# A change to a kernel

A Trainium2 kernel in raw Bass. Each change is traced through the code before it is run; then its result is given, and at the end why.

## The inputs

From the reference program:

~~~python
kernel_name = 'mk_early_fusion_d1_tok_img768_r4_8e5db4'
~~~

The reference program's inputs, by name, type and shape:

~~~text
x: float32 [2, 3, 64, 64]
txt: float32 [2, 32, 192]
L0_tok_W0: float32 [64, 48]
L0_tok_b0: float32 [64]
L0_tok_W1: float32 [64, 192]
L0_tok_b1: float32 [64]
L0_tok_W2: float32 [64, 768]
L0_tok_b2: float32 [64]
L0_tok_Wf: float32 [192, 192]
L0_tok_bf: float32 [192]
L0_tok_idx0: int32 [4096]
L0_tok_idx1: int32 [1024]
L0_tok_idx2: int32 [256]
L0_attn_qkv_w: float32 [192, 576]
L0_attn_qkv_b: float32 [576]
L0_attn_proj_w: float32 [192, 192]
L0_attn_proj_b: float32 [192]
L0_attn_fc1_w: float32 [192, 768]
L0_attn_fc1_b: float32 [768]
L0_attn_fc2_w: float32 [768, 192]
L0_attn_fc2_b: float32 [192]
L0_attn_ln1_w: float32 [192]
L0_attn_ln1_b: float32 [192]
L0_attn_ln2_w: float32 [192]
L0_attn_ln2_b: float32 [192]
L0_ffn_gate_w: float32 [32, 192]
L0_ffn_W1: float32 [32, 192, 512]
L0_ffn_b1: float32 [32, 512]
L0_ffn_W2: float32 [32, 512, 512]
L0_ffn_b2: float32 [32, 512]
L0_ffn_W3: float32 [32, 512, 64]
L0_ffn_b3: float32 [32, 64]
L0_ffn_Wl: float32 [32, 64, 192]
L0_ffn_bl: float32 [32, 192]
~~~

## The kernel

This version passes the check below. Parts that the changes do not touch are left out, as marked.

~~~python
from contextlib import ExitStack
import concourse.bass as bass
from concourse import mybir
ALU = mybir.AluOpType
ACT = mybir.ActivationFunctionType
AX_X = mybir.AxisListType.X
F32 = mybir.dt.float32
BF16 = mybir.dt.bfloat16
I32 = mybir.dt.int32
U32 = mybir.dt.uint32
NBATCH, CH, IMG = 2, 3, 64
TXT = 32
EMB = 64
D = 192
NIMG = IMG * IMG // 16
NTOK = NIMG + TXT
HEAD = 16
HID = 768
E = 32
EHID, BOT = 512, 64
LEVELS = ((1, 5, 6), (2, 3, 24), (4, 1, 96))
TC = 96
NC = NBATCH * NTOK // TC
CPB = NTOK // TC
NT = NBATCH * NTOK
DH = D // 2
HPH = D // 2 // 16
SLOTS = 128
GROUP = 32
LOAD_DMAS = 6
LANES = SLOTS // GROUP
MAXB = (2 * NT + E * (GROUP - 1)) // GROUP // LANES + 1
SHARED = 11520
EARLY = 6
WBUF = EARLY + LANES - 1
W1_AT, W2_AT, W3_AT, WL_AT, EXPERT_N = 0, 2 * 512, 6 * 512, 6 * 512 + 256, 6 * 512 + 256 + 192
ARENA = (WBUF + LANES) * EXPERT_N
NUMBER, ACTIVE, SPENT = range(3)
X2_SP = 4
NQ = 42
GROUPS = [(4 * g, min(4, NQ - 4 * g)) for g in range(11)]
PAIRS = [(2 * i, 0 if i < 16 else 1 if i < 20 else 2) for i in range(21)]
def dram_views(a):
    x = a["x"]
    v = {}
    v["x0"] = x.rearrange("b c y (h w) -> (y h) (b c) w", h=2)
    v["x1"] = x.rearrange("b c (p i) (h w) -> h p (b c) i w", i=2, h=4)
    v["x2"] = x.rearrange("b c (p i) (h w) -> h p (b c) i w", i=4, h=8)
    v["i0"] = a["L0_tok_idx0"].rearrange("(t p g) -> p t g", t=2, p=128)
    v["i1"] = a["L0_tok_idx1"].rearrange("(p k) -> p k", k=8)
    v["i2"] = a["L0_tok_idx2"].rearrange("(p k) -> p k", k=2)
    return v
def column(ap):
    return ap.rearrange("(n o) -> n o", o=1)
def row(ap):
    return ap.rearrange("(o n) -> o n", o=1)
def fusion_kernel(nc, a, out):
    rows = nc.dram_tensor("expert_rows", [(MAXB + 3) * SLOTS, D], F32, kind="Internal").ap()
    dv = dram_views(a)
    out_chunks = out.rearrange("b (c p) d -> (b c) p d", p=TC)
    with ExitStack() as ctx:
        def sb(name, shape, dt=F32):
            return ctx.enter_context(nc.sbuf_tensor(name, shape, dt))
        def sem(name):
            return ctx.enter_context(nc.semaphore(name))
        arena = sb("arena", [128, ARENA])
        shared = arena[:, EARLY * EXPERT_N:]
        room = ARENA - EARLY * EXPERT_N
        def carver(start=0, end=SHARED):
            at = [start]
            def carve(name, shape):
                n = 1
                for k in shape[1:]:
                    n *= k
                at[0] += n
                assert at[0] <= end, name
                v = shared[0:shape[0], at[0] - n:at[0]]
                if len(shape) == 3:
                    return v.rearrange("p (a b) -> p a b", b=shape[2])
                return v.rearrange("p (a b c) -> p a b c", b=shape[2], c=shape[3]) if len(shape) == 4 else v
            return carve
        early, late, attn = carver(), carver(NC * D), carver(3 * NC * D)
        before_blocks = carver(SHARED, room)
        routing = carver(3 * NC * D + 6 * NT)
        until_w3 = carver((WBUF - EARLY) * EXPERT_N + W3_AT * LANES, room)
        bank = [ctx.enter_context(nc.psum_tensor(f"bank{i}", [128, 512], F32)) for i in range(8)]
        ident = sb("ident", [128, 128]); ident_bf = sb("ident_bf", [128, 128], BF16)
        iota_slot = sb("iota_slot", [128, E])
        iota_lo = iota_slot[:, 0:32]
        neg_part = sb("neg_part", [128, 1])
        ones = sb("ones", [128, 128]); earlier = sb("earlier", [TC, TC]); heads = before_blocks("heads", [DH, DH])
        minus_half = sb("minus_half", [128, NC])
        hat1 = early("hat1", [128, NBATCH, NIMG]); hat2 = before_blocks("hat2", [32, NBATCH, NIMG])
        hat_t = early("hat_t", [128, NBATCH, NIMG])
        off1 = sb("off1", [128, NBATCH]); off2 = sb("off2", [32, NBATCH])
        x0 = early("x0", [128, 6, 32]); x1 = early("x1", [128, 6, 2, 16]); x2 = early("x2", [128, 6, 4, 8])
        x1r = early("x1r", [128, 24, 8]); x2r = early("x2r", [128, 96, 2])
        idx = sb("idx", [128, NQ], I32); hi_i = sb("hi_i", [128, NQ], I32); lo_i = sb("lo_i", [128, NQ], I32)
        hi_bf = sb("hi_bf", [128, NQ], BF16); lo_f = sb("lo_f", [128, NQ])
        lo_mask = [early("lo_mask0", [128, 32, 32]), early("lo_mask1", [128, 8, 8]), early("lo_mask2", [128, 2, 2])]
        hot_t = early("hot_t", [128, 2, 512]); hot = early("hot", [128, 2, 512])
        picked = early("picked", [128, 2, 384])
        feat = [early("feat0", [128, 2, 32 * 3]), early("feat1", [128, 2, 8 * 12]), early("feat2", [128, 2, 2 * 48])]
        w0 = early("w0", [EMB, 48]); w1 = early("w1", [EMB, 192]); w2 = early("w2", [EMB, 768])
        wf = early("wf", [DH, 2, D]); gate = early("gate", [E, D])
        eb = before_blocks("eb", [3 * E, EHID + BOT]); eb_rest = before_blocks("eb_rest", [3 * E, EHID + BOT])
        w2T = early("w2T", [96, 8, EMB]); w0T = before_blocks("w0T", [48, EMB]); w1T = before_blocks("w1T", [96, 2, EMB])
        wfT = before_blocks("wfT", [EMB, 3, D]); gateT = sb("gateT", [DH, 2, E])
        tb = sb("tb", [EMB, 3]); bf_bc = before_blocks("bf_bc", [TC, D])
        f0T = early("f0T", [48, 512]); f12T = early("f12T", [96, 4, 128])
        y0T = early("y0T", [EMB + 32, 512]); y1T = before_blocks("y1T", [EMB, 128]); y2T = before_blocks("y2T", [EMB, 32])
        g1 = before_blocks("g1", [128, D]); w0g2 = before_blocks("w0g2", [EMB + 32, D])
        h3 = sb("h3", [TC, NC, D]); x2t = late("x2t", [TC, NC, D]); xT = late("xT", [DH + 1, 2, NT])
        h1T = late("h1T", [128, 6, NT])
        h = before_blocks("h", [TC, NC, D]); an_room = sb("an_room", [128, NC * D]); norm_room = sb("norm_room", [128, NC * D])
        an = an_room[0:TC, :].rearrange("p (c d) -> p c d", c=NC); norm = norm_room[0:TC, :].rearrange("p (c d) -> p c d", c=NC)
        stats = sb("stats", [TC, NC, 6]); mv = sb("mv", [TC, NC, 2])
        var_e = sb("var_e", [TC, NC]); r1 = sb("r1", [TC, NC]); r2 = sb("r2", [TC, NC]); r12 = sb("r12", [TC, NC])
        rt = sb("rt", [TC, NC])
        qT = attn("qT", [DH, 2, NT]); oT = attn("oT", [DH + 1, 2, NT])
        qe = attn("qe", [DH, 2, NTOK]); ke = attn("ke", [TC, 2, D])
        kt = attn("kt", [TC, NC, D]); vt = attn("vt", [TC, NC, 2, DH + 1])
        kvx = attn("kvx", [DH, 4, DH + HPH]); ksum = sb("ksum", [DH, 4])
        ot = attn("ot", [TC, 2, D]); rz = sb("rz", [TC, NC, 2, HPH])
        qkv_w = before_blocks("qkv_w", [DH + 1, 2, 3 * D]); proj_w = before_blocks("proj_w", [DH + 1, 2, D])
        fc1_w = before_blocks("fc1_w", [DH, 2, HID]); fc2_w = before_blocks("fc2_w", [128, 6, D])
        fc1_b = sb("fc1_b", [128, 6]); fc2_bc = before_blocks("fc2_bc", [TC, D])
        lnw = sb("lnw", [DH, 4, 2])
        sc = routing("sc", [TC, NC, E]); sm = sb("sm", [TC, NC]); top = sb("top", [TC, NC, 8])
        topi = sb("topi", [TC, NC, 8], U32); topf = sb("topf", [TC, NC, 2]); tw = sb("tw", [TC, NC, 2])
        tws = sb("tws", [TC, NC]); oneh = routing("oneh", [TC, 2, NC, E]); sel = routing("sel", [TC, NC, E])
        pre = routing("pre", [TC, NC, E]); rank = routing("rank", [TC, NC, E])
        place = routing("place", [TC, NC, E]); placed = routing("placed", [TC, 2, NC, E])
        dest_f = sb("dest_f", [TC, NC, 2]); dest = sb("dest", [TC, NC, 2], I32)
        blk_i = routing("blk_i", [TC, E]).bitcast(I32); blk = routing("blk", [TC, 2, E])
        cum = routing("cum", [TC, 2, 2, E]); before = routing("before", [TC, 2, E]); due = routing("due", [TC, E]); takes = routing("takes", [TC, E]); row_0 = routing("row_0", [TC, E])
        part = sb("part", [128, 1]); facts = routing("facts", [TC, 3, E]); fact = sb("fact", [TC, 3])
        first_loads = sb("first_loads", [TC, E]); past = routing("past", [TC, E]); owner = sb("owner", [TC, 3, E]); owner_T = sb("owner_T", [3 * E, TC], BF16)
        lap = routing("lap", [1, 3, TC])
        slot_row = until_w3("slot_row", [TC, 2 * SLOTS]); hot_slot = until_w3("hot_slot", [TC, NC, 2 * SLOTS])
        number_of = sb("number_of", [1, TC], I32); slot_of = sb("slot_of", [1, TC + LANES], I32); load_of = sb("load_of", [1, TC, 2], I32); total = sb("total", [1, 3], I32); total_f = sb("total_f", [1, 1])
        ring = arena[:, 0:WBUF * EXPERT_N].rearrange("p (s n) -> p s n", n=EXPERT_N)
        work = arena[:, WBUF * EXPERT_N:]
        work_w1 = work[0:DH + 1, 0:LANES * 1024].rearrange("p (j k f) -> p j k f", j=LANES, k=2)
        work_w2 = work[:, LANES * 1024:LANES * 3072].rearrange("p (j k f) -> p j k f", j=LANES, k=4)
        work_w3 = work[:, LANES * 3072:LANES * 3328].rearrange("p (j k f) -> p j k f", j=LANES, k=4)
        work_wl = work[0:BOT + 1, LANES * 3328:LANES * EXPERT_N].rearrange("p (j f) -> p j f", j=LANES)
        gelu_of_one = sb("gelu_of_one", [1, 1])
        zero = before_blocks("zero", [SLOTS, D])
# ... lines 150 to 166 left out
        s_st = sem("stats_ready"); s_r = sem("rstd_ready"); s_n = sem("normed"); s_nT = sem("normed_turned")
# ... lines 168 to 171 left out
        s_pr = sem("proj_done"); s_x2r = sem("x2_ready"); s_base = sem("base_ready")
# ... lines 173 to 184 left out
        s_zd = sem("zeros_stored"); s_yfree = sem("block_y_free"); s_b2 = sem("block_biases_done"); s_own = sem("block_owners_ready"); s_eb = sem("biases_split"); s_bl = sem("biases_loaded")
# ... lines 186 to 193 left out
        def slots(which, at, n):
            _, found = nc.values_load_multi_w_load_instructions(
                slot_of[0:1, bass.ds(at, n)], [which], min_val=0, max_val=WBUF - 1,
                skip_runtime_bounds_check_because="a load's number modulo the length of the ring, worked out by ring_slot")
            return found
        def weights_number(eng, at):
            return eng.value_load(number_of[0:1, bass.ds(at + LANES - 1, 1)], min_val=1, max_val=E)
        def await_weights(eng, number):
            eng.wait_ge(s_kl, number)
            eng.nop(nofuse=True)
        def blocks(eng):
            return eng.value_load(total[0:1, 0:1], min_val=2 * NT // SLOTS, max_val=MAXB)
        def blocks_but(eng, n):
            return eng.value_load(total[0:1, n:n + 1], min_val=2 * NT // SLOTS - n, max_val=MAXB - n)
        def chained(eng, s):
            count = [0]
            def link(ins):
                count[0] += 1
                ins.then_inc(s, 1)
                eng.wait_ge(s, count[0])
            def count_up(ins):
                count[0] += 1
                ins.then_inc(s, 1)
                return count[0]
            return link, count_up
        def load_expert(sp, e, s, loaded):
            def at(name):
                return a[name][bass.ds(e, 1)]
            def into(p0, p1, at, n):
                return ring[p0:p1, bass.ds(s, 1), at:at + n]
            sp.dma_start(into(0, DH, W1_AT, 2 * EHID), at("L0_ffn_W1").rearrange("o (p k) h -> p o (k h)", k=2)).then_inc(loaded, 16)
            sp.dma_start(into(DH, DH + 1, W1_AT, 2 * EHID).rearrange("p o (k f) -> p (o k) f", k=2),
                         at("L0_ffn_b1").unsqueeze(1).to_broadcast([1, 2, EHID])).then_inc(loaded, 16)
            sp.dma_start(into(0, 128, W2_AT, 4 * EHID), at("L0_ffn_W2").rearrange("o (p k) h -> p o (k h)", k=4)).then_inc(loaded, 16)
            sp.dma_start(into(0, 128, W3_AT, 4 * BOT), at("L0_ffn_W3").rearrange("o (p k) h -> p o (k h)", k=4)).then_inc(loaded, 16)
            sp.dma_start(into(0, BOT, WL_AT, D), at("L0_ffn_Wl").rearrange("o p h -> p o h")).then_inc(loaded, 16)
            sp.dma_start(into(BOT, BOT + 1, WL_AT, D), at("L0_ffn_bl").unsqueeze(1)).then_inc(loaded, 16)
        @block.sync
        def _(sp):
# ... lines 233 to 244 left out
            sp.dma_start(rows.rearrange("(k p) d -> p k d", p=SLOTS),
                         zero[:, :].unsqueeze(1).to_broadcast([SLOTS, MAXB + 3, D])).then_inc(s_zd, 16)
            sp.wait_ge(s_tw, 16 * 9)
            sp.wait_ge(s_aw, 16 * 6)
            sp.wait_ge(s_mw, 16 * 6)
            def tell_loaded(k):
                sp.wait_ge(s_ld[k % 2], (k // 2 + 1) * 16 * LOAD_DMAS)
                sp.nop(nofuse=True).then_inc(s_kl, 1)
            def next_pair(k):
                _, found = nc.values_load_multi_w_load_instructions(
                    load_of[0:1, k:k + 2, :].rearrange("p o t -> p (o t)"), [mybir.EngineType.SP], min_val=0, max_val=E - 1)
                return found[0:2], found[2:4]
            for k in range(EARLY):
                load_expert(sp, k, k, s_ld[k % 2])
                if k:
                    tell_loaded(k - 1)
            tell_loaded(EARLY - 1)
            sp.wait_ge(s_zd, 16)
            sp.wait_ge(s_sched, 1)
            pair = next_pair(EARLY)
            for k in range(EARLY, E):
                expert, spent = pair[k % 2]
                sp.wait_ge(s_wlc, spent)
                sp.nop(nofuse=True)
                load_expert(sp, expert, k % WBUF, s_ld[k % 2])
                if k % 2 == 1 and k + 1 < E:
                    pair = next_pair(k + 1)
                if k > EARLY:
                    tell_loaded(k - 1)
            tell_loaded(E - 1)
            for c in range(NC):
                sp.wait_ge(s_fin, c + 1)
                sp.dma_start(out_chunks[c], an[:, c, :]).then_inc(s_out, 16)
            sp.wait_ge(s_out, 16 * NC)
        @block.gpsimd
        def _(pool):
# ... lines 281 to 293 left out
            pool.iota(off2[:, :], [[16, NBATCH]], base=0, channel_multiplier=-1,
                      allow_small_or_imprecise_dtypes=True).then_inc(s_off, 1)
            pool.memset(ones[:, :], 1.0).then_inc(s_cst, 1)
            pool.memset(minus_half[:, :], -0.5).then_inc(s_cst, 1)
            link(pool.memset(earlier[:, :], 1.0))
# ... lines 299 to 316 left out
            for i in range(3):
                pool.dma_start(tb[:, i:i + 1], column(a[f"L0_tok_b{i}"])).then_inc(s_tw, 16)
            pool.dma_start(bf_bc[:, :], row(a["L0_tok_bf"]).to_broadcast([TC, D])).then_inc(s_tw, 16)
            for b in range(NBATCH):
                pool.dma_start(h[TC - TXT:TC, CPB * b + CPB - 1, :], a["txt"][b]).then_inc(s_txt, 16)
# ... lines 322 to 331 left out
            def rstd(to, variance, eps, b):
                c = slice(CPB * b, CPB * (b + 1))
                link(pool.tensor_scalar(var_e[:, c], variance[:, c], eps, None, ALU.add))
                return pool.tensor_tensor(to[:, c], var_e[:, c], minus_half[0:TC, c], ALU.pow)
# ... lines 336 to 358 left out
            pool.tensor_copy(eb_bf[2 * E:3 * E, :], eb_rest[2 * E:3 * E, :]).then_inc(s_eb, 1)
            pool.wait_ge(s_eb, 1)
            pool.wait_ge(s_mw, 16 * 6)
            for c in range(NC):
                link(pool.tensor_tensor(base[:, c, :], h[:, c, :], x2t[:, c, :], ALU.add))
                pool.tensor_tensor(base[:, c, :], base[:, c, :], fc2_bc[:, :], ALU.add).then_inc(s_base, 1)
            for b in range(NBATCH):
                pool.wait_ge(s_st, 2 * NBATCH + b + 1)
                rstd(r1, mv[:, :, 1], 1e-5, b).then_inc(s_r, 1)
            pool.iota(slot_row[:, :], [[1, 2 * SLOTS]], base=SLOTS, channel_multiplier=0,
                      allow_small_or_imprecise_dtypes=True).then_inc(s_row, 1)
            def scatter_tokens(chunks):
                for c in chunks:
                    for k in range(2):
                        pool.indirect_dma_start(out=rows[:, :], out_offset=bass.IndirectOffsetOnAxis(ap=dest[:, c, k:k + 1], axis=0),
                                                in_=norm[:, c, :], in_offset=None).then_inc(s_sc, 16)
            def spread_owners(b1, at):
                pool.wait_ge(s_b2, b1)
                pool.nop(nofuse=True)
                pool.tensor_copy(own[:, :, :], owner_T[:, bass.ds(at, LANES)].unsqueeze(2).to_broadcast([3 * E, LANES, GROUP])).then_inc(s_own, 1)
            def fetch_wl(b1, at):
                found = slots(mybir.EngineType.Pool, at, LANES)
# ... lines 381 to 389 left out
                                           ring[0:BOT + 1, bass.ds(found[j], 1), WL_AT:WL_AT + D].rearrange("p o f -> p (o f)"))
                ins.then_inc(s_wlc, 1)
            def store_block(b1):
                pool.wait_ge(s_by, b1 + 1)
                pool.nop(nofuse=True)
                pool.dma_start(rows[bass.ds(b1 * SLOTS, SLOTS), :], by[:, :]).then_inc(s_ys, 16)
            pool.nop(nofuse=True).then_inc(s_yfree, 1)
            pool.nop(nofuse=True).then_inc(s_wlc, 1)
            pool.wait_ge(s_dest, 1)
            pool.wait_ge(s_zd, 16)
            scatter_tokens(range(NC - 2))
            pool.wait_ge(s_sched, 1)
            pool.wait_ge(s_own_c, 1)
            spread_owners(1, 0)
            scatter_tokens(range(NC - 2, NC))
            nb = blocks(pool)
            pool.wait_ge(s_xt, 2)
            fetch_wl(1, 0)
            spread_owners(2, LANES)
# ... lines 409 to 411 left out
            def free_y(stored):
                pool.wait_ge(s_ys, stored * 16)
                pool.nop(nofuse=True).then_inc(s_yfree, 1)
# ... lines 415 to 432 left out
        def _(dve):
# ... lines 434 to 441 left out
            link(dve.tensor_copy(lo_f[:, :], lo_i[:, :]))
            dve.wait_ge(s_id, 3)
            for l, (at, n) in enumerate(((0, 32), (32, 8), (40, 2))):
                w = 1 << LEVELS[l][1]
                last = dve.tensor_tensor(lo_mask[l][:, :, :], iota_lo[:, 0:w].unsqueeze(1).to_broadcast([128, n, w]),
                                         lo_f[:, at:at + n].unsqueeze(2).to_broadcast([128, n, w]), ALU.is_equal)
            link(last)
            dve.tensor_scalar(part[:, :], neg_part[:, :], -1.0, None, ALU.mult)
            dve.tensor_scalar(first_loads[:, :], iota_slot[0:TC, :], float(EARLY) - 0.5, None, ALU.is_lt)
            def ring_slot(to, number):
                for m in range(3):
                    last = dve.tensor_scalar(lap[:, m, :], number, (m + 1) * WBUF + 0.5, float(WBUF), ALU.is_gt, ALU.mult)
                link(last)
                dve.tensor_tensor(lap[:, 0, :], number, lap[:, 0, :], ALU.subtract)
                link(dve.scalar_tensor_tensor(out=lap[:, 1, :], in0=lap[:, 1, :], scalar=1.0, in1=lap[:, 2, :], op0=ALU.add, op1=ALU.add))
                link(dve.tensor_tensor(to, lap[:, 0, :], lap[:, 1, :], ALU.subtract))
            dve.wait_ge(s_off, 3)
            for l, (t, n) in enumerate(((hat1, 64), (hat2, 16))):
                p = t.shape[0]
                link(dve.tensor_scalar(t[:, :, :], hat_t[0:p, :, :], n / NIMG, 0.5 * n / NIMG - 0.5, ALU.mult, ALU.add))
                dve.tensor_scalar(t[:, :, :], t[:, :, :], 0.0, float(n - 1), ALU.max, ALU.min).then_inc(s_hatp, 1)
            for i, (q, l) in enumerate(PAIRS):
                f, w = LEVELS[l][2], 1 << LEVELS[l][1]
# ... lines 465 to 475 left out
            dve.wait_ge(s_tw, 16 * 9)
            dve.tensor_scalar(y1T[:, :], bank[3][0:EMB, 0:128], tb[:, 1:2], None, ALU.add).then_inc(s_yc, 1)
            dve.tensor_scalar(y2T[:, :], bank[3][0:EMB, 128:160], tb[:, 2:3], None, ALU.add).then_inc(s_yc, 1)
            dve.wait_ge(s_txt, 32)
            for c in range(NC + 1):
                if c < NC:
                    m = TC if c % CPB < CPB - 1 else TC - TXT
                    dve.wait_ge(s_h, c + 1)
                    dve.tensor_tensor(h[0:m, c, :], bank[6 + c % 2][0:m, 0:D], bf_bc[0:m, :], ALU.add).then_inc(s_hc, 1)
                if c >= 1:
                    dve.wait_ge(s_dc, done)
# ... lines 487 to 492 left out
            def normalise(dst, src, scale, c):
                return dve.tensor_scalar(dst[:, c, :], src[:, c, :], mv[:, c, 0:1], scale[:, c:c + 1],
                                         ALU.subtract, ALU.mult)
            def turned(first, k_lnw):
                for b in range(NBATCH):
                    for k in range(2):
                        i = 2 * k + b
                        dve.wait_ge(s_nT, first + 2 * b + k + 1)
                        dst = xT[0:DH, k, b * NTOK:(b + 1) * NTOK]
                        if k_lnw is None:
                            ins = dve.tensor_copy(dst, bank[i][0:DH, 0:NTOK])
                        else:
                            ins = dve.tensor_scalar(dst, bank[i][0:DH, 0:NTOK], lnw[:, k_lnw, k:k + 1],
                                                    lnw[:, k_lnw + 1, k:k + 1], ALU.mult, ALU.add)
                        ins.then_inc(s_xT, 1)
# ... lines 508 to 515 left out
            for i in range(4):
# ... lines 517 to 519 left out
                dve.scalar_tensor_tensor(out=qT[:, m, b * NTOK:(b + 1) * NTOK], in0=bank[4 + i][0:DH, 0:NTOK], scalar=0.0,
                                         in1=qe[:, i % 2, :], op0=ALU.max, op1=ALU.add).then_inc(s_qc, 1)
            for c in range(NC):
                dve.wait_ge(s_ke, c + 1)
                link(dve.tensor_scalar(ke[:, c % 2, :], ke[:, c % 2, :], 1.0, None, ALU.min))
                dve.scalar_tensor_tensor(out=kt[:, c, :], in0=bank[c % 4][0:TC, 0:D], scalar=0.0,
                                         in1=ke[:, c % 2, :], op0=ALU.max, op1=ALU.add).then_inc(s_kc, 1)
            dve.wait_ge(s_cst, 4)
            dve.wait_ge(s_kvs, 1)
            kvp = bank[2][0:DH, 0:4 * (DH + 1)].rearrange("p (g n) -> p g n", g=4)
            dve.tensor_tensor(kvx[:, :, 0:DH], kvp[:, :, 0:DH], heads[:, :].unsqueeze(1).to_broadcast([DH, 4, DH]), ALU.mult).then_inc(s_kvc, 1)
            link(dve.tensor_copy(ksum[:, :], kvp[:, :, DH]))
            one_column = heads[:, :].rearrange("p (h d) -> p h d", d=HEAD)[:, :, 0]
            dve.tensor_tensor(kvx[:, :, DH:DH + HPH], one_column.unsqueeze(1).to_broadcast([DH, 4, HPH]),
                              ksum[:, :].unsqueeze(2).to_broadcast([DH, 4, HPH]), ALU.mult).then_inc(s_kvc, 1)
            def attended(c):
                return bank[4 + c % 2][0:TC, 0:2 * (DH + HPH)].rearrange("p (m n) -> p m n", m=2)
            def invert(c):
                dve.wait_ge(s_o, c + 1)
                return count_up(dve.reciprocal(rz[:, c, :, :], attended(c)[:, :, DH:DH + HPH]))
            def divide(c, inverted):
                if c >= 2:
                    dve.wait_ge(s_oT, c - 1)
                dve.wait_ge(s_dc, inverted)
                for m in range(2):
                    ins = dve.tensor_tensor(ot[:, c % 2, m * DH:(m + 1) * DH].rearrange("p (h d) -> p h d", d=HEAD),
                                            attended(c)[:, m, 0:DH].rearrange("p (h d) -> p h d", d=HEAD),
                                            rz[:, c, m, :].unsqueeze(2).to_broadcast([TC, HPH, HEAD]), ALU.mult)
                ins.then_inc(s_oc, 1)
            for c in range(3):
                divide(c, invert(c))
            for c in range(NC):
                dve.wait_ge(s_pr, c + 1)
                ins = dve.tensor_tensor(x2t[:, c, :], bank[c % 2][0:TC, 0:D], an[:, c, :], ALU.add)
                ins.then_inc(s_x2r, 1)
# ... lines 555 to 605 left out
            link(dve.reciprocal(tws[:, :], tws[:, :]))
            link(dve.tensor_tensor(tw[:, :, :], top[:, :, 0:2], tws[:, :].unsqueeze(2).to_broadcast([TC, NC, 2]), ALU.mult))
            link(dve.memset(pre[:, 0, :], 0.0))
            dve.wait_ge(s_rk, 1)
            counts = bank[5][0:TC, 0:NC * E].rearrange("p (c e) -> p c e", c=NC)
            def add_chunk(c):
                return dve.tensor_tensor(pre[:, c + 1, :], pre[:, c, :], counts[:, c, :], ALU.add)
            dve.tensor_reduce(takes[:, :], bank[5][0:TC, 0:NC * E].rearrange("p (c e) -> p e c", c=NC), AX_X, ALU.add)
            link(add_chunk(0))
            dve.tensor_scalar(due[:, :], takes[:, :], float(GROUP - 1), None, ALU.add)
            link(add_chunk(1))
            dve.tensor_copy(blk_i[:, :], due[:, :])
            link(add_chunk(2))
            dve.tensor_scalar(blk_i[:, :], blk_i[:, :], GROUP.bit_length() - 1, None, ALU.logical_shift_right)
            link(add_chunk(3))
            dve.scalar_tensor_tensor(out=blk[:, 1, :], in0=takes[:, :], scalar=0.0, in1=first_loads[:, :], op0=ALU.is_gt, op1=ALU.max)
            dve.tensor_copy(blk[:, 0, :], blk_i[:, :])
            link(add_chunk(4))
            dve.tensor_copy(cum[:, 0, :, :], blk[:, :, :])
# ... lines 625 to 651 left out
            dve.scalar_tensor_tensor(out=owner[:, :, :], in0=before[:, 0:1, :].to_broadcast([TC, 3, E]), scalar=part[0:TC, 0:1],
                                     in1=past[:, :].unsqueeze(1).to_broadcast([TC, 3, E]), op0=ALU.is_le, op1=ALU.mult).then_inc(s_own_m, 1)
            link(dve.tensor_scalar(total_f[0:1, :], upto[0:1, 0, E - 1:E], float(LANES - 1), None, ALU.add))
            dve.memset(slot_of[0:1, TC:], 0)
# ... lines 656 to 666 left out
            dve.wait_ge(s_own_T, 1)
            dve.tensor_copy(owner_T[:, :], bank[7][0:3 * E, 0:TC]).then_inc(s_own_c, 1)
            dve.wait_ge(s_row, 1)
            for c in range(NC):
# ... lines 671 to 677 left out
            def copy_turned(dst, src, done):
                for g in range(2):
                    dve.tensor_copy(dst[:, 2 * g:2 * g + 2, :],
                                    src[:, g * 2 * SLOTS:(g + 1) * 2 * SLOTS].rearrange("p (k s) -> p k s", k=2)).then_inc(done[g], 1)
            def copy_h1(b1):
                dve.wait_ge(s_t1, b1)
                dve.nop(nofuse=True)
                copy_turned(bh1T, bank[2], s_h1T)
            def copy_h2(b1):
                dve.wait_ge(s_t2, b1)
                dve.nop(nofuse=True)
                copy_turned(bh2T, bank[3], s_h2T)
            def copy_w2(found, g, j):
                return dve.tensor_copy(work_w2[:, j, 2 * g:2 * g + 2, :].rearrange("p k f -> p (k f)"),
                                       ring[:, bass.ds(found[j], 1), W2_AT + g * 1024:W2_AT + (g + 1) * 1024].rearrange("p o f -> p (o f)"))
            def fetch_w2(found, b1, g, done):
                if b1 is not None:
                    dve.wait_ge((s_w2h, s_w2)[g], b1)
                    dve.nop(nofuse=True)
                for j in range(LANES - 1):
                    ins = copy_w2(found, g, j)
                ins.then_inc(done, 1)
            def fetch_w3(found):
                for j in range(LANES):
                    ins = dve.tensor_copy(work_w3[:, j, :, :].rearrange("p k f -> p (k f)"),
                                          ring[:, bass.ds(found[j], 1), W3_AT:W3_AT + 4 * BOT].rearrange("p o f -> p (o f)"))
                ins.then_inc(s_w3c, 1)
            def copy_z(b1):
                dve.wait_ge(s_w3, b1 + 1)
                dve.nop(nofuse=True)
                dve.tensor_copy(bz[:, :], bank[5][:, 0:BOT]).then_inc(s_z, 1)
            def copy_zT(b1, at):
                dve.wait_ge(s_tz, b1)
                dve.nop(nofuse=True)
                dve.tensor_tensor(bzT[0:BOT, :].rearrange("p (j s) -> p j s", j=LANES),
                                  bank[7][0:BOT, 0:SLOTS].rearrange("p (j s) -> p j s", j=LANES),
                                  b3_of[:, bass.ds(at, LANES)].unsqueeze(2).to_broadcast([BOT, LANES, GROUP]), ALU.add).then_inc(s_zT, 1)
            dve.nop(nofuse=True).then_inc(s_w3c, 1)
            nb, most = blocks(dve), blocks_but(dve, 1)
# ... lines 717 to 750 left out
            for c in range(NC):
# ... lines 752 to 754 left out
                dve.scalar_tensor_tensor(out=an[:, c, :], in0=picked_y[c][:, 1, :], scalar=tw[:, c, 1:2],
                                         in1=norm[:, c, :], op0=ALU.mult, op1=ALU.add).then_inc(s_fin, 1)
        @block.scalar
        def _(act):
# ... lines 759 to 789 left out
            act.wait_ge(s_wT, 1)
            act.copy(w2T[:, :, :], bank[0][0:96, :].rearrange("p (g e) -> p g e", g=8)).then_inc(s_wTc, 1)
            act.wait_ge(s_wT, 2)
            act.copy(w0T[:, :], bank[1][0:48, 0:64]).then_inc(s_wTc, 1)
            act.copy(w1T[:, :, :], bank[1][0:96, 64:192].rearrange("p (g e) -> p g e", g=2)).then_inc(s_wTc, 1)
            act.copy(wfT[:, 2, :], bank[1][0:EMB, 192:384]).then_inc(s_wTc, 1)
            act.wait_ge(s_wT, 3)
            act.copy(w0g2[0:EMB, :], bank[2][0:EMB, 0:D]).then_inc(s_wTc, 1)
            act.copy(wfT[:, 1, :], bank[2][0:EMB, D:2 * D]).then_inc(s_wTc, 1)
            act.wait_ge(s_wT, 4)
            act.copy(gateT[:, :, :], bank[3][0:DH, 0:64].rearrange("p (k e) -> p k e", k=2)).then_inc(s_wTc, 1)
            act.wait_ge(s_fT, 1)
            act.copy(f0T[:, :], bank[0][0:48, :]).then_inc(s_fTc, 1)
            act.wait_ge(s_y, 1)
            act.wait_ge(s_tw, 16 * 9)
            act.activation(y0T[0:EMB, :], bank[2][0:EMB, :], ACT.Identity, bias=tb[:, 0:1]).then_inc(s_yc, 1)
            act.wait_ge(s_g, 1)
            act.copy(g1[:, :], bank[4][:, 0:D]).then_inc(s_gc, 1)
            act.wait_ge(s_g, 2)
            act.copy(w0g2[EMB:EMB + 32, :], bank[5][0:32, 0:D]).then_inc(s_gc, 1)
            for i in range(4):
                act.wait_ge(s_q, i + 1)
# ... lines 812 to 835 left out
            def load_block(b1):
                act.dma_start(bx[:, :], rows[bass.ds(b1 * SLOTS, SLOTS), :]).then_inc(s_xl, 16)
            def copy_x(b1, x_at):
                act.wait_ge(s_xt, b1)
                act.nop(nofuse=True)
                act.copy(bxT[0:DH, :, :], x_at[0:DH, 0:2 * SLOTS].rearrange("p (k s) -> p k s", k=2)).then_inc(s_xc, 1)
            def copy_x_and_load(b1):
                copy_x(b1, bank[4])
                load_block(b1 + 1)
            def gelu_1(b1):
                act.wait_ge(s_w1, b1)
                act.nop(nofuse=True)
                for g in range(2):
                    act.activation(bh1[:, 2 * g:2 * g + 2, :], bank[0][:, :].rearrange("s (p k) -> s k p", k=4)[:, 2 * g:2 * g + 2, :],
                                   ACT.Gelu).then_inc(s_h1[g], 1)
            def gelu_2(b1):
                act.wait_ge(s_w2, b1)
                act.nop(nofuse=True)
                for g in range(2):
                    act.activation(bh2[:, 2 * g:2 * g + 2, :], bank[1][:, :].rearrange("s (p k) -> s k p", k=4)[:, 2 * g:2 * g + 2, :],
                                   ACT.Gelu).then_inc(s_h2[g], 1)
            def copy_w1(found, j):
                return act.copy(work_w1[:, j, :, :].rearrange("p k f -> p (k f)"),
                                ring[0:DH + 1, bass.ds(found[j], 1), W1_AT:W1_AT + 2 * EHID].rearrange("p o f -> p (o f)"))
            def copy_w2_last(found, b1):
                if b1 is not None:
                    act.wait_ge(s_w2h, b1)
                    act.nop(nofuse=True)
                j = LANES - 1
                act.copy(work_w2[:, j, 0:2, :].rearrange("p k f -> p (k f)"),
                         ring[:, bass.ds(found[j], 1), W2_AT:W2_AT + 1024].rearrange("p o f -> p (o f)")).then_inc(s_w2a, 1)
            def fetch_w2_second(found):
                j = LANES - 1
                act.copy(work_w2[:, j, 2:4, :].rearrange("p k f -> p (k f)"),
                         ring[:, bass.ds(found, 1), W2_AT + 1024:W2_AT + 2048].rearrange("p o f -> p (o f)")).then_inc(s_w2e, 1)
            def copy_y(b1):
                act.wait_ge(s_wl, b1 + 1)
                act.nop(nofuse=True)
                act.wait_ge(s_yfree, b1)
                act.nop(nofuse=True)
                act.copy(by[:, :], bank[6][0:SLOTS, 0:D]).then_inc(s_by, 1)
# ... lines 877 to 935 left out
        def _(pe):
            pe.wait_ge(s_hi, 1)
            pe.wait_ge(s_id, 3)
            def keep_warm(n, free):
                for _ in range(n):
                    pe.matmul(bank[free][:, 0:128], ident[:, :], ident[:, :], start=True, stop=True)
            def spread(g):
                q, n = GROUPS[g]
                if g >= 2:
                    pe.wait_ge(s_hot, g - 1)
                for k in range(n):
                    ins = pe.matmul(bank[4 + g % 2][:, k * 128:(k + 1) * 128], hi_bf[:, q + k:q + k + 1].to_broadcast([128, 128]),
                                    ident_bf[:, :], start=True, stop=True)
                ins.then_inc(s_bc, 1)
# ... lines 950 to 1008 left out
            pe.wait_ge(s_fTc, 2)
            pe.matmul(bank[2][0:EMB, :], w0T[:, :], f0T[:, :], start=True, stop=True).then_inc(s_y, 1)
            t1 = f12T[:, 0:2, :].rearrange("p b (t g) -> p b t g", g=2)
            t2 = f12T[:, 2:4, :].rearrange("p b (t g) -> p b t g", g=8)
# ... lines 1013 to 1018 left out
            pe.wait_ge(s_yc, 3)
            pe.matmul(bank[4][:, 0:D], y1T[:, :], wfT[:, 1, :], start=True, stop=True).then_inc(s_g, 1)
            pe.matmul(bank[5][0:32, 0:D], y2T[:, :], wfT[:, 2, :], start=True, stop=True).then_inc(s_g, 1)
            keep_warm(3, 6)
            pe.wait_ge(s_gc, 2)
# ... lines 1024 to 1032 left out
            def turn_normed(first):
                for b in range(NBATCH):
                    keep_warm(8, 4)
                    pe.wait_ge(s_n, first + CPB * (b + 1))
                    for k in range(2):
                        for t in range(CPB):
                            ins = pe.transpose(bank[2 * k + b][0:DH, t * TC:(t + 1) * TC],
                                               norm[:, b * CPB + t, k * DH:(k + 1) * DH], ident[0:TC, 0:TC])
                        ins.then_inc(s_nT, 1)
# ... lines 1042 to 1072 left out
            def attend(c):
                if c >= 2:
                    pe.wait_ge(s_oc, c - 1)
                for m in range(2):
                    ins = pe.matmul(bank[4 + c % 2][0:TC, m * (DH + HPH):(m + 1) * (DH + HPH)],
                                    qT[:, m, c * TC:(c + 1) * TC], kvx[:, c // CPB * 2 + m, :], start=True, stop=True)
                ins.then_inc(s_o, 1)
            def turn_out(c):
                pe.wait_ge(s_oc, c + 1)
                if c >= 2:
                    pe.wait_ge(s_oTc, c - 1)
                for m in range(2):
                    ins = pe.transpose(bank[6 + c % 2][0:DH, m * TC:(m + 1) * TC], ot[:, c % 2, m * DH:(m + 1) * DH],
                                       ident[0:TC, 0:TC])
                ins.then_inc(s_oT, 1)
            def project(c):
                pe.wait_ge(s_oTc, c + 1)
                if c >= 2:
                    pe.wait_ge(s_x2r, c - 1)
                for m in range(2):
                    r = DH + m
                    ins = pe.matmul(bank[c % 2][0:TC, 0:D], oT[0:r, m, c * TC:(c + 1) * TC], proj_w[0:r, m, :],
                                    start=(m == 0), stop=(m == 1))
                ins.then_inc(s_pr, 1)
            pe.wait_ge(s_mw, 16 * 6)
            attend(0)
# ... lines 1099 to 1133 left out
            pe.matmul(bank[5][0:TC, 0:NC * E], ones[0:TC, 0:TC], flat, start=True, stop=True)
            pe.matmul(bank[5][0:TC, NC * E:2 * NC * E], earlier[:, :], flat, start=True, stop=True).then_inc(s_rk, 1)
            pe.wait_ge(s_fact, 1)
            for t in range(3):
                ins = pe.matmul(bank[6][0:1, t * TC:(t + 1) * TC], fact[:, t:t + 1], ident[0:TC, 0:TC], start=True, stop=True)
            ins.then_inc(s_tab, 1)
            pe.wait_ge(s_own_m, 1)
            pe.transpose(bank[7][0:3 * E, 0:TC], owner[:, :, :].rearrange("p r e -> p (r e)"), ident[0:TC, 0:TC]).then_inc(s_own_T, 1)
            def gather_block(i, to):
                for k in range(2):
                    for c in range(NC):
                        if i == 0 and k == 0:
                            pe.wait_ge(s_hs, c + 1)
                        ins = pe.matmul(to[0:DH, k * SLOTS:(k + 1) * SLOTS], norm[:, c, :].rearrange("t (p k) -> t k p", k=2)[:, k, :],
                                        hot_slot[:, c, i * SLOTS:(i + 1) * SLOTS], start=(c == 0), stop=(c == NC - 1))
                ins.then_inc(s_xt, 1)
            def turn_block(loads):
                pe.wait_ge(s_xl, loads * 16)
                pe.nop(nofuse=True)
                for k in range(2):
                    ins = pe.transpose(bank[4][0:DH, k * SLOTS:(k + 1) * SLOTS], bx[:, :].rearrange("s (p k) -> s k p", k=2)[:, k, :], ident[:, :])
                ins.then_inc(s_xt, 1)
            def lane(j):
                return slice(j * GROUP, (j + 1) * GROUP)
            def w1_block(b1):
                pe.wait_ge(s_w1c, b1)
                pe.nop(nofuse=True)
                pe.wait_ge(s_xc, b1)
                pe.nop(nofuse=True)
                for k in range(2):
                    r = DH + k
                    for j in range(LANES):
                        ins = pe.matmul(bank[0][lane(j), :], bxT[0:r, k, lane(j)], work_w1[0:r, j, k, :], start=(k == 0), stop=(k == 1))
                ins.then_inc(s_w1, 1)
            def turn_hidden(b1, hidden, ready, to, done):
                for k in range(4):
                    if k % 2 == 0:
                        pe.wait_ge(ready[k // 2], b1)
                        pe.nop(nofuse=True)
                    ins = pe.transpose(to[:, k * SLOTS:(k + 1) * SLOTS], hidden[:, k, :], ident[:, :])
                ins.then_inc(done, 1)
# ... lines 1175 to 1191 left out
            def add_b2(b1):
                pe.wait_ge(s_own, b1)
                pe.nop(nofuse=True)
                pe.matmul(bank[1][:, :], own[:, :, :].rearrange("p j s -> p (j s)"), eb_bf[:, 0:EHID], start=True, stop=False).then_inc(s_b2, 1)
            def w3_block(b1):
                pe.wait_ge(s_w3c, b1 + 1)
                pe.nop(nofuse=True)
                for k in range(4):
                    if k % 2 == 0:
                        pe.wait_ge(s_h2T[k // 2], b1)
                        pe.nop(nofuse=True)
                    for j in range(LANES):
                        ins = pe.matmul(bank[5][lane(j), 0:BOT], bh2T[:, k, lane(j)], work_w3[:, j, k, :], start=(k == 0), stop=(k == 3))
                ins.then_inc(s_w3, 1)
            def turn_z(b1):
                pe.wait_ge(s_z, b1)
                pe.nop(nofuse=True)
                pe.transpose(bank[7][0:BOT, 0:SLOTS], bz[:, :], ident[:, :]).then_inc(s_tz, 1)
            def wl_block(b1):
                pe.wait_ge(s_wlc, b1 + 1)
                pe.nop(nofuse=True)
                pe.wait_ge(s_zT, b1)
                pe.nop(nofuse=True)
                pe.wait_ge(s_by, b1)
                pe.nop(nofuse=True)
                for j in range(LANES):
                    ins = pe.matmul(bank[6][lane(j), 0:D], bzT[:, lane(j)], work_wl[:, j, :], start=True, stop=True)
                ins.then_inc(s_wl, 1)
# ... lines 1220 to 1224 left out
            pe.wait_ge(s_own_c, 1)
            pe.matmul(bank[5][0:BOT, 0:TC], eb_bf[:, EHID:], owner_T[:, :], start=True, stop=True).then_inc(s_b3, 1)
            gather_block(0, bank[4])
            gather_block(1, bank[7])
# ... lines 1229 to 1236 left out
            def to_next_block(b1, after):
                w1_block(after)
                turn_hidden(b1, bh2, s_h2, bank[3], s_t2)
                turn_block(b1)
                turn_hidden(after, bh1, s_h1, bank[2], s_t1)
                w3_block(b1)
                add_b2(after)
                w2_half(after, 0)
                turn_z(b1)
                w2_half(after, 1)
                wl_block(b1)
# ... lines 1248 to 1253 left out
_INS = (["x", "txt"] + [f"L0_tok_{n}" for n in ("W0", "b0", "W1", "b1", "W2", "b2", "Wf", "bf", "idx0", "idx1", "idx2")]
# ... lines 1255 to 1257 left out
def kernel(**inputs):
# ... lines 1259 to 1264 left out
    for name in _INS:
        a = _np.ascontiguousarray(inputs[name])
        arrays[f"in_{name}_dram"] = a
        args[name] = nc.dram_tensor(f"in_{name}_dram", a.shape, _mybir.dt.from_np(a.dtype), kind="ExternalInput").ap()
    out = nc.dram_tensor("out_0_dram", (NBATCH, NTOK, D), F32, kind="ExternalOutput").ap()
# ... lines 1270 to 1273 left out
~~~

## The check

Each version is built for the chip and then run in the instruction-level simulator with its race detector on. The run must end, and the outputs must be finite and agree with the reference within bounds. A version can fail by a data race, a semaphore race, a deadlock, NaN or inf, wrong values, a read of memory that it has not written, or a refusal by the build. The simulator fills memory that was never written with NaN and refuses most reads of bytes that still belong to an earlier tile. The race detector takes semaphore waits and drains, with what follows from them, as order. Queue order serves between TensorE's matmuls and transposes, except in the row-tile case below; on another engine it does not order a compute instruction's write after an earlier compute instruction's read, whatever the distance. It also counts as data races, when nothing orders them, two engines on one PSUM bank and 32-partition quadrant, reads included; two matmuls from different row tiles of one tiling mode into one bank and quadrant; and two Pool instructions in which different Q7 cores both read or both write the same 16 partitions, the cores being counted from each operand's start partition. A wait on an engine's compute instruction covers its earlier compute instructions. Most reads of SBUF or PSUM bytes last written under another tensor's name are refused, padding included.

## Change 1, to the kernel above

~~~diff
--- before.py
+++ after.py
@@ -31,8 +31,8 @@
 LANES = SLOTS // GROUP
 MAXB = (2 * NT + E * (GROUP - 1)) // GROUP // LANES + 1
 SHARED = 11520
-EARLY = 6
-WBUF = EARLY + LANES - 1
+FIRST, EARLY = 6, 9
+WBUF = FIRST + LANES - 1
 W1_AT, W2_AT, W3_AT, WL_AT, EXPERT_N = 0, 2 * 512, 6 * 512, 6 * 512 + 256, 6 * 512 + 256 + 192
 ARENA = (WBUF + LANES) * EXPERT_N
 NUMBER, ACTIVE, SPENT = range(3)
@@ -64,8 +64,9 @@
         def sem(name):
             return ctx.enter_context(nc.semaphore(name))
         arena = sb("arena", [128, ARENA])
-        shared = arena[:, EARLY * EXPERT_N:]
-        room = ARENA - EARLY * EXPERT_N
+        shared = arena[:, FIRST * EXPERT_N:]
+        room = ARENA - FIRST * EXPERT_N
+        ring_end = (WBUF - FIRST) * EXPERT_N
         def carver(start=0, end=SHARED):
             at = [start]
             def carve(name, shape):
@@ -79,18 +80,21 @@
                     return v.rearrange("p (a b) -> p a b", b=shape[2])
                 return v.rearrange("p (a b c) -> p a b c", b=shape[2], c=shape[3]) if len(shape) == 4 else v
             return carve
-        early, late, attn = carver(), carver(NC * D), carver(3 * NC * D)
+        early, late, attn = carver(), carver(ring_end, ring_end + 4 * NT), carver(0, ring_end)
         before_blocks = carver(SHARED, room)
-        routing = carver(3 * NC * D + 6 * NT)
-        until_w3 = carver((WBUF - EARLY) * EXPERT_N + W3_AT * LANES, room)
+        until_w2 = carver(ring_end + W2_AT * LANES, room)
+        routing = until_w2
+        until_w3 = carver(ring_end + W3_AT * LANES, room)
         bank = [ctx.enter_context(nc.psum_tensor(f"bank{i}", [128, 512], F32)) for i in range(8)]
         ident = sb("ident", [128, 128]); ident_bf = sb("ident_bf", [128, 128], BF16)
         iota_slot = sb("iota_slot", [128, E])
         iota_lo = iota_slot[:, 0:32]
         neg_part = sb("neg_part", [128, 1])
-        ones = sb("ones", [128, 128]); earlier = sb("earlier", [TC, TC]); heads = before_blocks("heads", [DH, DH])
+        ones = sb("ones", [128, 128]); earlier = sb("earlier", [TC, TC])
         minus_half = sb("minus_half", [128, NC])
         hat1 = early("hat1", [128, NBATCH, NIMG]); hat2 = before_blocks("hat2", [32, NBATCH, NIMG])
+        w0T = before_blocks("w0T", [48, EMB]); w1T = before_blocks("w1T", [96, 2, EMB]); wfT = before_blocks("wfT", [EMB, 3, D])
+        heads = before_blocks("heads", [DH, DH])
         hat_t = early("hat_t", [128, NBATCH, NIMG])
         off1 = sb("off1", [128, NBATCH]); off2 = sb("off2", [32, NBATCH])
         x0 = early("x0", [128, 6, 32]); x1 = early("x1", [128, 6, 2, 16]); x2 = early("x2", [128, 6, 4, 8])
@@ -104,14 +108,13 @@
         w0 = early("w0", [EMB, 48]); w1 = early("w1", [EMB, 192]); w2 = early("w2", [EMB, 768])
         wf = early("wf", [DH, 2, D]); gate = early("gate", [E, D])
         eb = before_blocks("eb", [3 * E, EHID + BOT]); eb_rest = before_blocks("eb_rest", [3 * E, EHID + BOT])
-        w2T = early("w2T", [96, 8, EMB]); w0T = before_blocks("w0T", [48, EMB]); w1T = before_blocks("w1T", [96, 2, EMB])
-        wfT = before_blocks("wfT", [EMB, 3, D]); gateT = sb("gateT", [DH, 2, E])
+        w2T = early("w2T", [96, 8, EMB]); gateT = sb("gateT", [DH, 2, E])
         tb = sb("tb", [EMB, 3]); bf_bc = before_blocks("bf_bc", [TC, D])
         f0T = early("f0T", [48, 512]); f12T = early("f12T", [96, 4, 128])
         y0T = early("y0T", [EMB + 32, 512]); y1T = before_blocks("y1T", [EMB, 128]); y2T = before_blocks("y2T", [EMB, 32])
         g1 = before_blocks("g1", [128, D]); w0g2 = before_blocks("w0g2", [EMB + 32, D])
         h3 = sb("h3", [TC, NC, D]); x2t = late("x2t", [TC, NC, D]); xT = late("xT", [DH + 1, 2, NT])
-        h1T = late("h1T", [128, 6, NT])
+        h1T = before_blocks("h1T", [128, 6, NT])
         h = before_blocks("h", [TC, NC, D]); an_room = sb("an_room", [128, NC * D]); norm_room = sb("norm_room", [128, NC * D])
         an = an_room[0:TC, :].rearrange("p (c d) -> p c d", c=NC); norm = norm_room[0:TC, :].rearrange("p (c d) -> p c d", c=NC)
         stats = sb("stats", [TC, NC, 6]); mv = sb("mv", [TC, NC, 2])
@@ -135,7 +138,7 @@
         blk_i = routing("blk_i", [TC, E]).bitcast(I32); blk = routing("blk", [TC, 2, E])
         cum = routing("cum", [TC, 2, 2, E]); before = routing("before", [TC, 2, E]); due = routing("due", [TC, E]); takes = routing("takes", [TC, E]); row_0 = routing("row_0", [TC, E])
         part = sb("part", [128, 1]); facts = routing("facts", [TC, 3, E]); fact = sb("fact", [TC, 3])
-        first_loads = sb("first_loads", [TC, E]); past = routing("past", [TC, E]); owner = sb("owner", [TC, 3, E]); owner_T = sb("owner_T", [3 * E, TC], BF16)
+        first_loads = sb("first_loads", [TC, E]); one_block = sb("one_block", [TC, E]); past = routing("past", [TC, E]); owner = sb("owner", [TC, 3, E]); owner_T = sb("owner_T", [3 * E, TC], BF16)
         lap = routing("lap", [1, 3, TC])
         slot_row = until_w3("slot_row", [TC, 2 * SLOTS]); hot_slot = until_w3("hot_slot", [TC, NC, 2 * SLOTS])
         number_of = sb("number_of", [1, TC], I32); slot_of = sb("slot_of", [1, TC + LANES], I32); load_of = sb("load_of", [1, TC, 2], I32); total = sb("total", [1, 3], I32); total_f = sb("total_f", [1, 1])
@@ -255,19 +258,22 @@
                     load_of[0:1, k:k + 2, :].rearrange("p o t -> p (o t)"), [mybir.EngineType.SP], min_val=0, max_val=E - 1)
                 return found[0:2], found[2:4]
             for k in range(EARLY):
+                if k == FIRST:
+                    tell_loaded(k - 1)
+                    sp.wait_ge(s_pr, NC)
                 load_expert(sp, k, k, s_ld[k % 2])
-                if k:
+                if k and k != FIRST:
                     tell_loaded(k - 1)
             tell_loaded(EARLY - 1)
             sp.wait_ge(s_zd, 16)
             sp.wait_ge(s_sched, 1)
             pair = next_pair(EARLY)
             for k in range(EARLY, E):
-                expert, spent = pair[k % 2]
+                expert, spent = pair[(k - EARLY) % 2]
                 sp.wait_ge(s_wlc, spent)
                 sp.nop(nofuse=True)
                 load_expert(sp, expert, k % WBUF, s_ld[k % 2])
-                if k % 2 == 1 and k + 1 < E:
+                if (k - EARLY) % 2 == 1 and k + 1 < E:
                     pair = next_pair(k + 1)
                 if k > EARLY:
                     tell_loaded(k - 1)
@@ -448,6 +454,8 @@
             link(last)
             dve.tensor_scalar(part[:, :], neg_part[:, :], -1.0, None, ALU.mult)
             dve.tensor_scalar(first_loads[:, :], iota_slot[0:TC, :], float(EARLY) - 0.5, None, ALU.is_lt)
+            link(dve.tensor_scalar(one_block[:, :], iota_slot[0:TC, :], FIRST - 0.5, float(GROUP), ALU.is_gt, ALU.mult))
+            dve.tensor_tensor(one_block[:, :], one_block[:, :], first_loads[:, :], ALU.mult)
             def ring_slot(to, number):
                 for m in range(3):
                     last = dve.tensor_scalar(lap[:, m, :], number, (m + 1) * WBUF + 0.5, float(WBUF), ALU.is_gt, ALU.mult)
@@ -612,7 +620,7 @@
                 return dve.tensor_tensor(pre[:, c + 1, :], pre[:, c, :], counts[:, c, :], ALU.add)
             dve.tensor_reduce(takes[:, :], bank[5][0:TC, 0:NC * E].rearrange("p (c e) -> p e c", c=NC), AX_X, ALU.add)
             link(add_chunk(0))
-            dve.tensor_scalar(due[:, :], takes[:, :], float(GROUP - 1), None, ALU.add)
+            dve.scalar_tensor_tensor(out=due[:, :], in0=takes[:, :], scalar=float(GROUP - 1), in1=one_block[:, :], op0=ALU.add, op1=ALU.max)
             link(add_chunk(1))
             dve.tensor_copy(blk_i[:, :], due[:, :])
             link(add_chunk(2))
~~~

### Trace

1. The diff, hunk by hunk.
- Constants: FIRST=6, EARLY=9. WBUF stays 9.
- `shared`, `room` and `ring_end` are based on FIRST.
- Carvers: `late` goes to ring_end, `attn` to 0, `routing` to until_w2. `before_blocks` is unchanged at SHARED.
- Carve order: w0T, w1T, wfT and heads now follow hat2. h1T moves to before_blocks.
- `one_block` is a new [96,32] tensor.
- SP: loads 6..8 follow `sp.wait_ge(s_pr, NC)`, and pair parity is counted from EARLY.
- DVE: two instructions build one_block. `due` becomes a scalar_tensor_tensor with add, then max.

2. Sizes. EXPERT_N = 3072+256+192 = 3520. ARENA = 13*3520 = 45760. FIRST*3520 = 21120, so room = 24640 and ring_end = 10560. NTOK=288, NT=576, NC=6, D=192. The arena size is unchanged. The growth is one_block, 128 bytes per partition.

3. Do the carvers fit?
- early adds up to 10100 in the printed carves, under 11520.
- attn: qT 1152, oT 2304, qe 2880, ke 3264, kt 4416, vt 5580, kvx 5988, ot 6372, under 10560.
- late: x2t 10560..11712 and xT 11712..12864, exactly the end.
- before_blocks: hat2 11520..12032, w0T to 12096, w1T to 12224, wfT to 12800, heads to 12896, eb to 13472, eb_rest to 14048, bf_bc to 14240, y1T to 14368, y2T to 14400, g1 to 14592, w0g2 to 14784, h1T to 18240, h to 19392, qkv_w to 20544, proj_w to 20928, fc1_w to 22464, fc2_w to 23616, fc2_bc to 23808, zero to 24000. That is under 24640, with 640 left for unseen carves.
- routing: 14656 plus 2528 = 17184.
- until_w3: 22848 plus 256 plus 1536 = 24640, exact.
No printed carve trips its assertion.

4. late now ends at 12864 while before_blocks starts at 11520. Which names share 11520..12864? hat2, w0T, w1T and wfT lie under the tail of x2t and under xT. They serve the tokenizer matmuls, which precede the first normalise. heads is different: it holds 12800..12896, and xT reaches 12864. The overlap is 64 columns on partitions 0..95. Is heads still live when xT is written?

5. xT element (k, t) sits at 11712 + 576k + t. Column 12800 is k=1, t=512, and column 12863 is k=1, t=575. `turned` writes `xT[0:DH, k, b * NTOK:(b + 1) * NTOK]`. With b=1, k=1 it fills 12576..12863 on partitions 0..95, so it covers `heads[:, 0:64]`. The first turned call supplies the q and k products, which come before attention. Afterwards DVE waits s_kvs and runs `dve.tensor_tensor(kvx[:, :, 0:DH], kvp[:, :, 0:DH], heads[:, :]...ALU.mult)`, then reads `one_column` from heads columns 0, 16, 32, 48, 64, 80. Four of these six columns hold normalised activations in place of 0 or 1. No printed line rewrites heads between.

6. Is this overlap also a race? heads is filled near the Pool constants, ahead of the rstd calls in the Pool program (the fill itself is left out). The DVE xT write follows s_nT, and normed values depend on Pool's rstd, which comes later on Pool than the constants. The heads read follows s_kvs, which PE raises after using k and v, themselves from xT. So write, overwrite and read appear ordered. All are slices of one tensor, `arena`, so no other-name refusal applies and the bytes are written. The result is wrong data without a report.

7. What does the wrong mask do? For tokens 512..575 the values in features 96..191 act as mask entries. Columns 0..63 of every group of kv are multiplied by values of order one with either sign, so the block-diagonal mask for heads 0..3 of each half is gone. The denominators for these heads become sums of signed terms. `dve.reciprocal(rz...)` of a nonzero fp32 stays finite. The attention output is wrong in two thirds of its columns, then projection, MLP and routing carry it on. This is far above rounding.

8. Are the new SP waits sound? k=5: load 5, tell 4. k=6: tell 5, wait s_pr 6, load 6. k=7: load 7, tell 6. k=8: load 8, tell 7. Then tell 8. s_ld[0] gets load 6 only after load 4 is awaited, and s_ld[1] gets load 7 after load 5. s_kl counts each load once. proj does not depend on s_kl in the printed lines, so no cycle is seen. Slots 6..8 are shared 0..10560, which holds attn and early. The sixth project finishes after all oT reads, and x2t starts at 10560, so it is untouched.

9. Pair parity. next_pair(9) serves k=9 and 10. At k=10, (10-9)%2=1 loads pair 11. At k=30, 21%2=1 loads pair 31, entries 31 and 32 of 96. Closed.

10. one_block: iota > 5.5 gives 32 for e>=6, times first_loads (e<8.5) leaves e=6, 7, 8. The link covers the first write and, being later on DVE, first_loads as well. due = max(takes+31, 32) gives an idle expert one group and leaves takes>=1 unchanged. The operands are SBUF fp32 from partition 0. Closed.

11. zero now sits at 23808..24000, inside hot_slot (23104..24640). The zero store reads it by DMA until s_zd. The DVE hot_slot loop waits `s_row`, which Pool raises before its own `pool.wait_ge(s_zd, 16)`. Is the DVE write ordered after the store? In the printed lines only SP and Pool wait on s_zd. SP raises s_kl 1..9 before its wait. The loop body and several DVE lines are left out, so a wait may be there. This is a possible race, not a settled one.

12. h1T against routing: h1T 14784..18240 overlaps sc and its followers. Those are written after the gate on final normed tokens, hence after fc2 has read h1T. fc2_w against slot_row: the iota follows the s_st waits for the last statistics, again after fc2.

13. Weighing. The overwrite of `heads[:, 0:64]` by xT follows from printed carves and happens on every schedule. It yields finite wrong values. The zero store against hot_slot would be met earlier as a race if no hidden wait orders it. The forecast is wrong values, with a data race as the main alternative.

Verdict before the run: it gives wrong values (chance of passing: 5 in 100).

### Result

The version failed with a data race.

~~~text
RaceCondition: Single-core race (core 0)
WRITE(arena) without proper synchronization with prior op READ(arena) that updates zeros_stored to 16, but this WRITE only waited on zeros_stored >= 0. The prior op is SDMA packets on HWDGE queue of SP (qSPDynamicHW) engines 0,1,2,3,4,5,6,7,8,9,10,11,12,13,14,15 (#28 on engine 0).
Prior Instruction I-82 :  SP DMACopy wait:S[stats_ready]>=1 out=[dt.float32@expert_rows_set:[[192, 128], [24576, 20], [1, 192]]] in=[dt.float32@arena_set+44928:[[45760, 128], [0, 20], [1, 192]]] queue=qSPDynamicHW mode=Copy oob_is_err=True cce_op=AluOpType.bypass single_packet=False ant_dge_precooked=True  update:S[zeros_stored]+=16
Current Instruction I-2447 : DVE TensorScalarPtr out=[dt.float32@arena_set+44736:[[45760, 96], [1, 256]]] in=[dt.float32@arena_set+43968:[[45760, 96], [1, 256]], dt.float32@dest_f_set+4:[[12, 96], [1, 1]]] op0=AluOpType.is_equal reverse0=False op1=AluOpType.bypass reverse1=False apply_transpose=False is_tensor_scalar_addr=False is_scalar_tensor_tensor=False is_tensor_tensor_scan=False negate_second_output=False 
~~~

## Trying a fix

Step 11's possible race: 44928 is `zero` (21120 + 23808), and the write at 44736 is `hot_slot` chunk 2, reaching 44992, after `h1T` shifted `zero`. DVE needs its own `s_zd` wait. Steps 4 and 5's `heads` overlap also needs mending: `y1T` takes its place.

~~~diff
--- before.py
+++ after.py
@@ -95,5 +95,5 @@
         hat1 = early("hat1", [128, NBATCH, NIMG]); hat2 = before_blocks("hat2", [32, NBATCH, NIMG])
         w0T = before_blocks("w0T", [48, EMB]); w1T = before_blocks("w1T", [96, 2, EMB]); wfT = before_blocks("wfT", [EMB, 3, D])
-        heads = before_blocks("heads", [DH, DH])
+        y1T = before_blocks("y1T", [EMB, 128]); heads = before_blocks("heads", [DH, DH])
         hat_t = early("hat_t", [128, NBATCH, NIMG])
         off1 = sb("off1", [128, NBATCH]); off2 = sb("off2", [32, NBATCH])
@@ -112,5 +112,5 @@
         tb = sb("tb", [EMB, 3]); bf_bc = before_blocks("bf_bc", [TC, D])
         f0T = early("f0T", [48, 512]); f12T = early("f12T", [96, 4, 128])
-        y0T = early("y0T", [EMB + 32, 512]); y1T = before_blocks("y1T", [EMB, 128]); y2T = before_blocks("y2T", [EMB, 32])
+        y0T = early("y0T", [EMB + 32, 512]); y2T = before_blocks("y2T", [EMB, 32])
         g1 = before_blocks("g1", [128, D]); w0g2 = before_blocks("w0g2", [EMB + 32, D])
         h3 = sb("h3", [TC, NC, D]); x2t = late("x2t", [TC, NC, D]); xT = late("xT", [DH + 1, 2, NT])
@@ -676,4 +676,5 @@
             dve.tensor_copy(owner_T[:, :], bank[7][0:3 * E, 0:TC]).then_inc(s_own_c, 1)
             dve.wait_ge(s_row, 1)
+            dve.wait_ge(s_zd, 16)
             for c in range(NC):
                 last = dve.tensor_scalar(hot_slot[:, c, :], slot_row[:, :], dest_f[:, c, 0:1], None, ALU.is_equal)
~~~

The wait puts every `hot_slot` write after the store, which SP issues without needing them, so no cycle arises. `y1T` takes 12800..12928 and dies with `wfT` before `xT` is written; `heads` moves to 12928..13024, past 12864. Carves from `y2T` on keep their places, so the total is unchanged. The remaining risk is the block loop, not yet reached, and entry 32 read by `next_pair(31)`. Passing is likelier than not. Chance of passing: 77 in 100.

The patched version passed the check.

The run confirms the cure: DVE's own wait orders each `hot_slot` write after the store's reads, giving up their overlap. "DVE needs its own `s_zd` wait" is too strong: Pool could also wait on `s_zd` before raising `s_row`. Whether the `heads` move was needed rests on carve arithmetic and on the left-out fill of `heads`; no run tested the wait without that move. That `y1T` is dead before `xT` is written partly rests on left-out lines. The patched version was not run on a chip.

## Why change 1 failed

The rule that decides the case: a semaphore raised by Pool carries to DVE only the order that Pool already had when it raised it. Pool raised `s_row` ahead of its own `pool.wait_ge(s_zd, 16)`, so waiting on `s_row` told DVE nothing of the store.

In the passing kernel `zero` lay at 20352..20544 of `shared`, below the start of `until_w3` at 22848. Distance had protected these lines.

The rule is the checker's. The Trainium skill's page "DMA: Bandwidth & Descriptors" agrees that only the full completion count shows the data has moved, so the hazard is real on a chip: a late read would store one-hot values in place of zeros. They are finite and likely end in padding rows only (not run).

The trace in hindsight. Step 13 went wrong. Step 11 had the exact pair: `zero` inside `hot_slot`, and `s_row` raised before `pool.wait_ge(s_zd, 16)`. It left the case as "a possible race, not a settled one", and step 13 then ranked wrong values first, assuming that an unprinted wait might order DVE. The printed design pointed the other way. The passing layout kept `zero` clear of `hot_slot`, so its DVE loop needed no wait on `s_zd`, and no hunk added one. Step 11 also never computed the old address or the chunks that collide, 2 and 3.

Step 13 itself says the race would be met earlier. Values are compared only after the run, so the race had to rank above the overwrite.

The `heads` overlap of steps 4 and 5 stands by arithmetic: `xT` ends at 12864 and `heads` began at 12800. That it spoils the mask rests on the left-out fill, which step 6 places before the `xT` write; when step 13 says that the overwrite follows from printed carves on every schedule, it claims more than the printed lines show. The failing run stopped without showing its effect. The patched version lacks the overlap, since `heads` starts at 12928 there, so no run shows what it would have done to the values. The carve totals in step 3 recount correctly.

To carry over. When a change to the carves moves a DMA's source buffer, recompute its old and new address, and for each buffer it newly overlaps follow the DMA's completion semaphore through to that buffer's writer. A wait placed after the increment that the writer relies on gives no order through that increment.
